# Pool-engine halving-tree row reductions split by level and interleaved with the embedding gathers in the Pool instruction order

A Trainium2 kernel in raw Bass, reviewed for correctness before it was run.

## The reference

~~~python
import numpy as np
import jax
import jax.numpy as jnp
def _softmax(x, axis=-1):
    return jax.nn.softmax(x, axis=axis)
def _gelu(x):
    return jax.nn.gelu(x, approximate=True)
def _silu(x):
    return jax.nn.silu(x)
def _sigmoid(x):
    return jax.nn.sigmoid(x)
def _layernorm(x, axis=-1, eps=1e-05):
    m = jnp.mean(x, axis=axis, keepdims=True)
    v = jnp.var(x, axis=axis, keepdims=True)
    return (x - m) / jnp.sqrt(v + eps)
def _scatter_add(tgt, idx, src, axis=0):
    return tgt.at[idx].add(src)
def _segment_sum(src, seg, n):
    return jax.ops.segment_sum(src, seg, n)
kernel_name = 'mk_dlrm_tower_d1_rec_r8_158832'
def setup_inputs(seed: int=0):
    np.random.seed(seed)
    _w = jnp.asarray
    def _rec_inputs():
        import jax
        import jax.numpy as jnp
        _tk = jax.random.key(seed)
        dense_ctx = jax.random.normal(jax.random.fold_in(_tk, 190), (2048, 16), jnp.float32)
        ids = jnp.stack([jax.random.randint(jax.random.fold_in(_tk, 200 + f), (2048,), 0, v, jnp.int32) for f, v in enumerate([125000, 1000, 12500, 1000, 125000, 1250, 125000, 1250, 1000, 1000, 1000, 1000, 1000, 1000, 1000, 1250, 1250, 12500, 1000, 1000, 1250, 1000, 1000, 1250, 12500, 12500, 12500, 1250, 1000, 1000, 12500, 1250, 12500, 1250, 1250, 1250, 1250, 1250, 1250, 1250])], axis=1)
        tbl_0 = 0.05 * jax.random.normal(jax.random.fold_in(_tk, 500 + 0), (125000, 64), jnp.float32)
        tbl_1 = 0.05 * jax.random.normal(jax.random.fold_in(_tk, 500 + 1), (1000, 64), jnp.float32)
        tbl_2 = 0.05 * jax.random.normal(jax.random.fold_in(_tk, 500 + 2), (12500, 64), jnp.float32)
        tbl_3 = 0.05 * jax.random.normal(jax.random.fold_in(_tk, 500 + 3), (1000, 64), jnp.float32)
        tbl_4 = 0.05 * jax.random.normal(jax.random.fold_in(_tk, 500 + 4), (125000, 64), jnp.float32)
        tbl_5 = 0.05 * jax.random.normal(jax.random.fold_in(_tk, 500 + 5), (1250, 64), jnp.float32)
        tbl_6 = 0.05 * jax.random.normal(jax.random.fold_in(_tk, 500 + 6), (125000, 64), jnp.float32)
        tbl_7 = 0.05 * jax.random.normal(jax.random.fold_in(_tk, 500 + 7), (1250, 64), jnp.float32)
        tbl_8 = 0.05 * jax.random.normal(jax.random.fold_in(_tk, 500 + 8), (1000, 64), jnp.float32)
        tbl_9 = 0.05 * jax.random.normal(jax.random.fold_in(_tk, 500 + 9), (1000, 64), jnp.float32)
        tbl_10 = 0.05 * jax.random.normal(jax.random.fold_in(_tk, 500 + 10), (1000, 64), jnp.float32)
        tbl_11 = 0.05 * jax.random.normal(jax.random.fold_in(_tk, 500 + 11), (1000, 64), jnp.float32)
        tbl_12 = 0.05 * jax.random.normal(jax.random.fold_in(_tk, 500 + 12), (1000, 64), jnp.float32)
        tbl_13 = 0.05 * jax.random.normal(jax.random.fold_in(_tk, 500 + 13), (1000, 64), jnp.float32)
        tbl_14 = 0.05 * jax.random.normal(jax.random.fold_in(_tk, 500 + 14), (1000, 64), jnp.float32)
        tbl_15 = 0.05 * jax.random.normal(jax.random.fold_in(_tk, 500 + 15), (1250, 64), jnp.float32)
        tbl_16 = 0.05 * jax.random.normal(jax.random.fold_in(_tk, 500 + 16), (1250, 64), jnp.float32)
        tbl_17 = 0.05 * jax.random.normal(jax.random.fold_in(_tk, 500 + 17), (12500, 64), jnp.float32)
        tbl_18 = 0.05 * jax.random.normal(jax.random.fold_in(_tk, 500 + 18), (1000, 64), jnp.float32)
        tbl_19 = 0.05 * jax.random.normal(jax.random.fold_in(_tk, 500 + 19), (1000, 64), jnp.float32)
        tbl_20 = 0.05 * jax.random.normal(jax.random.fold_in(_tk, 500 + 20), (1250, 64), jnp.float32)
        tbl_21 = 0.05 * jax.random.normal(jax.random.fold_in(_tk, 500 + 21), (1000, 64), jnp.float32)
        tbl_22 = 0.05 * jax.random.normal(jax.random.fold_in(_tk, 500 + 22), (1000, 64), jnp.float32)
        tbl_23 = 0.05 * jax.random.normal(jax.random.fold_in(_tk, 500 + 23), (1250, 64), jnp.float32)
        tbl_24 = 0.05 * jax.random.normal(jax.random.fold_in(_tk, 500 + 24), (12500, 64), jnp.float32)
        tbl_25 = 0.05 * jax.random.normal(jax.random.fold_in(_tk, 500 + 25), (12500, 64), jnp.float32)
        tbl_26 = 0.05 * jax.random.normal(jax.random.fold_in(_tk, 500 + 26), (12500, 64), jnp.float32)
        tbl_27 = 0.05 * jax.random.normal(jax.random.fold_in(_tk, 500 + 27), (1250, 64), jnp.float32)
        tbl_28 = 0.05 * jax.random.normal(jax.random.fold_in(_tk, 500 + 28), (1000, 64), jnp.float32)
        tbl_29 = 0.05 * jax.random.normal(jax.random.fold_in(_tk, 500 + 29), (1000, 64), jnp.float32)
        tbl_30 = 0.05 * jax.random.normal(jax.random.fold_in(_tk, 500 + 30), (12500, 64), jnp.float32)
        tbl_31 = 0.05 * jax.random.normal(jax.random.fold_in(_tk, 500 + 31), (1250, 64), jnp.float32)
        tbl_32 = 0.05 * jax.random.normal(jax.random.fold_in(_tk, 500 + 32), (12500, 64), jnp.float32)
        tbl_33 = 0.05 * jax.random.normal(jax.random.fold_in(_tk, 500 + 33), (1250, 64), jnp.float32)
        tbl_34 = 0.05 * jax.random.normal(jax.random.fold_in(_tk, 500 + 34), (1250, 64), jnp.float32)
        tbl_35 = 0.05 * jax.random.normal(jax.random.fold_in(_tk, 500 + 35), (1250, 64), jnp.float32)
        tbl_36 = 0.05 * jax.random.normal(jax.random.fold_in(_tk, 500 + 36), (1250, 64), jnp.float32)
        tbl_37 = 0.05 * jax.random.normal(jax.random.fold_in(_tk, 500 + 37), (1250, 64), jnp.float32)
        tbl_38 = 0.05 * jax.random.normal(jax.random.fold_in(_tk, 500 + 38), (1250, 64), jnp.float32)
        tbl_39 = 0.05 * jax.random.normal(jax.random.fold_in(_tk, 500 + 39), (1250, 64), jnp.float32)
        _rk = jax.random.fold_in(_tk, 7)
        W_top1 = 0.0354441 * jax.random.normal(jax.random.fold_in(_tk, 801), (796, 512), jnp.float32)
        W_top2 = 0.0441942 * jax.random.normal(jax.random.fold_in(_tk, 802), (512, 256), jnp.float32)
        W_top3 = 0.0625 * jax.random.normal(jax.random.fold_in(_tk, 803), (256, 1), jnp.float32)
        b_top1 = jnp.zeros((512,), jnp.float32)
        b_top2 = jnp.zeros((256,), jnp.float32)
        return (dense_ctx, ids, tbl_0, tbl_1, tbl_2, tbl_3, tbl_4, tbl_5, tbl_6, tbl_7, tbl_8, tbl_9, tbl_10, tbl_11, tbl_12, tbl_13, tbl_14, tbl_15, tbl_16, tbl_17, tbl_18, tbl_19, tbl_20, tbl_21, tbl_22, tbl_23, tbl_24, tbl_25, tbl_26, tbl_27, tbl_28, tbl_29, tbl_30, tbl_31, tbl_32, tbl_33, tbl_34, tbl_35, tbl_36, tbl_37, tbl_38, tbl_39, W_top1, b_top1, W_top2, b_top2, W_top3)
    dense_ctx, ids, tbl_0, tbl_1, tbl_2, tbl_3, tbl_4, tbl_5, tbl_6, tbl_7, tbl_8, tbl_9, tbl_10, tbl_11, tbl_12, tbl_13, tbl_14, tbl_15, tbl_16, tbl_17, tbl_18, tbl_19, tbl_20, tbl_21, tbl_22, tbl_23, tbl_24, tbl_25, tbl_26, tbl_27, tbl_28, tbl_29, tbl_30, tbl_31, tbl_32, tbl_33, tbl_34, tbl_35, tbl_36, tbl_37, tbl_38, tbl_39, W_top1, b_top1, W_top2, b_top2, W_top3 = _rec_inputs()
    def _L0_rec_setup():
        import jax, jax.numpy as jnp
        import numpy as np
        def _pair_indices(num_fields):
            i_idx, j_idx = np.triu_indices(num_fields, k=1)
            return (jnp.asarray(i_idx), jnp.asarray(j_idx))
        key = jax.random.key(seed)
        k1, k2 = jax.random.split(key)
        B, F, D = (256, 40, 64)
        P = F * (F - 1) // 2
        x = jax.random.normal(k1, (B, F, D), dtype=jnp.float32)
        W = jax.random.normal(k2, (P, D, D), dtype=jnp.float32) * (1.0 / np.sqrt(D))
        return {'x': x, 'W': W}
    _L0_rec_all = _L0_rec_setup()
    _L0_rec_in = {k: v for k, v in _L0_rec_all.items() if k in ('W',)}
    del _L0_rec_all
    return {'dense_ctx': dense_ctx, 'ids': ids, 'tbl_0': tbl_0, 'tbl_1': tbl_1, 'tbl_2': tbl_2, 'tbl_3': tbl_3, 'tbl_4': tbl_4, 'tbl_5': tbl_5, 'tbl_6': tbl_6, 'tbl_7': tbl_7, 'tbl_8': tbl_8, 'tbl_9': tbl_9, 'tbl_10': tbl_10, 'tbl_11': tbl_11, 'tbl_12': tbl_12, 'tbl_13': tbl_13, 'tbl_14': tbl_14, 'tbl_15': tbl_15, 'tbl_16': tbl_16, 'tbl_17': tbl_17, 'tbl_18': tbl_18, 'tbl_19': tbl_19, 'tbl_20': tbl_20, 'tbl_21': tbl_21, 'tbl_22': tbl_22, 'tbl_23': tbl_23, 'tbl_24': tbl_24, 'tbl_25': tbl_25, 'tbl_26': tbl_26, 'tbl_27': tbl_27, 'tbl_28': tbl_28, 'tbl_29': tbl_29, 'tbl_30': tbl_30, 'tbl_31': tbl_31, 'tbl_32': tbl_32, 'tbl_33': tbl_33, 'tbl_34': tbl_34, 'tbl_35': tbl_35, 'tbl_36': tbl_36, 'tbl_37': tbl_37, 'tbl_38': tbl_38, 'tbl_39': tbl_39, 'W_top1': W_top1, 'b_top1': b_top1, 'W_top2': W_top2, 'b_top2': b_top2, 'W_top3': W_top3, 'L0_rec_W': _L0_rec_in['W']}
def reference(dense_ctx, ids, tbl_0, tbl_1, tbl_2, tbl_3, tbl_4, tbl_5, tbl_6, tbl_7, tbl_8, tbl_9, tbl_10, tbl_11, tbl_12, tbl_13, tbl_14, tbl_15, tbl_16, tbl_17, tbl_18, tbl_19, tbl_20, tbl_21, tbl_22, tbl_23, tbl_24, tbl_25, tbl_26, tbl_27, tbl_28, tbl_29, tbl_30, tbl_31, tbl_32, tbl_33, tbl_34, tbl_35, tbl_36, tbl_37, tbl_38, tbl_39, W_top1, b_top1, W_top2, b_top2, W_top3, L0_rec_W):
    import jax
    import jax.numpy as jnp
    def _L0_rec_ref(x, W):
        import jax, jax.numpy as jnp
        import numpy as np
        def _pair_indices(num_fields):
            i_idx, j_idx = np.triu_indices(num_fields, k=1)
            return (jnp.asarray(i_idx), jnp.asarray(j_idx))
        B, F, D = x.shape
        i_idx, j_idx = _pair_indices(F)
        vi = x[:, i_idx, :]
        vj = x[:, j_idx, :]
        viW = jnp.einsum('bpd,pde->bpe', vi, W)
        out = jnp.einsum('bpe,bpe->bp', viW, vj)
        return out
    e = jnp.stack([tbl_0[ids[:, 0]], tbl_1[ids[:, 1]], tbl_2[ids[:, 2]], tbl_3[ids[:, 3]], tbl_4[ids[:, 4]], tbl_5[ids[:, 5]], tbl_6[ids[:, 6]], tbl_7[ids[:, 7]], tbl_8[ids[:, 8]], tbl_9[ids[:, 9]], tbl_10[ids[:, 10]], tbl_11[ids[:, 11]], tbl_12[ids[:, 12]], tbl_13[ids[:, 13]], tbl_14[ids[:, 14]], tbl_15[ids[:, 15]], tbl_16[ids[:, 16]], tbl_17[ids[:, 17]], tbl_18[ids[:, 18]], tbl_19[ids[:, 19]], tbl_20[ids[:, 20]], tbl_21[ids[:, 21]], tbl_22[ids[:, 22]], tbl_23[ids[:, 23]], tbl_24[ids[:, 24]], tbl_25[ids[:, 25]], tbl_26[ids[:, 26]], tbl_27[ids[:, 27]], tbl_28[ids[:, 28]], tbl_29[ids[:, 29]], tbl_30[ids[:, 30]], tbl_31[ids[:, 31]], tbl_32[ids[:, 32]], tbl_33[ids[:, 33]], tbl_34[ids[:, 34]], tbl_35[ids[:, 35]], tbl_36[ids[:, 36]], tbl_37[ids[:, 37]], tbl_38[ids[:, 38]], tbl_39[ids[:, 39]]], axis=1)
    z = _L0_rec_ref(e, L0_rec_W)
    z = z.reshape(z.shape[0], -1)
    h = jnp.concatenate([z, dense_ctx], axis=1)
    h = jnp.maximum(h @ W_top1 + b_top1, 0.0)
    h = jnp.maximum(h @ W_top2 + b_top2, 0.0)
    y = h @ W_top3
    return y
_drawn_inputs = setup_inputs
def setup_inputs(seed=0):
    import zlib
    import numpy as np
    out = dict(_drawn_inputs(seed))
    spreads = {'b_top1': (0.0, 0.1), 'b_top2': (0.0, 0.1)}
    factors = {}
    for name, (base, spread) in spreads.items():
        noise = np.random.default_rng([zlib.crc32(name.encode()), seed]).standard_normal(out[name].shape)
        drawn = base * np.exp(spread * noise) if base else spread * noise
        out[name] = jnp.asarray(drawn.astype(out[name].dtype))
    for name, factor in factors.items():
        out[name] = (out[name] * factor).astype(out[name].dtype)
    return out
~~~

## The kernel before

This version passed the check below.

Parts that the change does not touch are left out, as marked.

~~~python
import concourse.bass as bass
from concourse import mybir
from contextlib import ExitStack
import itertools
BATCH, FIELDS, DIM = 2048, 40, 64
PAIRS = FIELDS * (FIELDS - 1) // 2
DENSE, H1, H2 = 16, 512, 256
P = 128
CB = 512
CHUNKS = BATCH // CB
SUB = CB // P
T = FIELDS // 2
FT = 4
FF = 2 * FT
KEPT = 6
MORE = range(2 * FT, 2 * KEPT)
FIRST_X = 30
XS = range(FIRST_X, FIRST_X + (T - 2 * FT) // 2)
KIND = (0, 0, 1, 1)
ROW_REST = 4
ROW_RING = 3
REDUCE_LAG = 3
VECTOR_RING = 3
VECTOR_EVERY = 5
VECTOR_SPACE = 10
POOL_RING = 2
POOL_EVERY = (4, 4, 4, 2)
LEVELS = (32, 16, 8, 4, 2, 1)
MADE = (2, 3)
MADE_FIELDS = range(2 * MADE[0], 2 * MADE[1] + 2)
CHOICES, CHOICE_ROWS = 8, 125
TABLE_PARTS = ((0, 112), (112, CHOICE_ROWS))
FIELD_ORDER = [0, 1, 2, 3, 8, 9, 10, 11, 4, 5, 6, 7] + list(range(12, FIELDS))
TILE = 32
TILES = P // TILE
SUMB = 2
PRING = 6
LAG = 4
UBUF = 3
GRING = 3
SLOT = 4
WRING = 7
PIECE_RING = 3
HUBS = (FT, KEPT)
SWAPS = (T, T + 1)
HUB_OF = dict(zip(SWAPS, HUBS))
ROLES = {FT: KEPT, FT + 1: KEPT + 1, KEPT: FT, KEPT + 1: FT + 1, SWAPS[0]: SWAPS[1]}
EARLY = 9
SINGLE = range(4, 10)
EARLY_EVERY = 2
ZTWO = 2
EMB_RING = 12
TSTEPS = T // 2
M1, M2 = H1 // P, H2 // P
TOP_GROUPS = M1 + M2 + 1
TOP_FIRST = 20
TOP_EVERY = 19
TURN_LAG = 8
HOLD = 2
TRANSPOSE_LEAD = 2
LANDING = (11, 17, 18, 18)
FIRST_PART = 44
FIRST_STEPS = 2
CHUNK_STEPS = {1: (115, 3.9), 2: (277, 4.9), 3: (477, 4.9)}
POOL_FROM = 275
# ... lines 66 to 97 left out
RUNS = {0: (((6, 0, 5), (4, 5, 6), (6, 6, 8)), ((7, 0, 6), (5, 6, 8))),
        1: (((4, 0, 4), (2, 4, 5), (0, 5, 6), (2, 6, 8)), ((5, 0, 4), (3, 4, 6), (1, 6, 8)))}
AGAINST = {0: range(FF), 1: [f % FT for f in range(FF)]}
# ... lines 101 to 104 left out
ROW_TILES = list(range(FT, T)) + [0, 1]
ALL_ROWS = ROW_TILES + list(XS)
def runs_of(t):
    return RUNS[t] if t in RUNS else tuple(((2 * t + h, 0, FF),) for h in (0, 1))
def row_pairs(t):
    out, seen = [], set()
    for runs in runs_of(t):
        for at, first, last in runs:
            for f in AGAINST.get(t, range(FF))[first:last]:
                new = f != at and (at, f) not in seen and (f, at) not in seen and (t not in RUNS or f < at or f == at + 1)
                seen.add((at, f))
                out.append((at, f) if new else None)
    return out
# ... lines 118 to 131 left out
COLUMN_STEPS = [make_columns(kind) for kind in (0, 1)]
ROW_STEPS = [make_row_steps(kind) for kind in (0, 1)]
N_COLUMNS = [len(x) for x in COLUMN_STEPS]
PARTS = 2
def make_whole(kind):
    steps, rows = [], list(ROW_STEPS[kind])
    count = len(rows)
    every = (N_COLUMNS[kind] - ROW_REST) / count
    for m, step in enumerate(COLUMN_STEPS[kind]):
        while rows and m >= (count - len(rows)) * every:
            assert max(tiles_used(rows[0])) <= max(max(tiles_used(x)) for x in COLUMN_STEPS[kind][:m + 1])
# ... lines 143 to 160 left out
def spread(columns, rows):
    every = (len(columns) + 1) / (len(rows) + 1)
    out = []
    for m in range(len(columns) + 1):
        count = len(rows) if m == len(columns) else min(len(rows), int((m + 1) / every))
        out += rows[sum(x[0] == "row" for x in out):count]
        out += columns[m:m + 1]
    return out
FIRST = make_first()
N = len(FIRST)
STEPS = [FIRST] + [make_whole(kind) for kind in KIND[1:]]
assert all(len(x) == N for x in STEPS)
COLUMNS = [[n for n, s in enumerate(steps) if s[0] != "row"] for steps in STEPS]
ROWS = [[n for n, s in enumerate(steps) if s[0] == "row"] for steps in STEPS]
COLUMN_COUNT = [N_COLUMNS[kind] for kind in KIND]
assert [len(x) for x in COLUMNS] == COLUMN_COUNT
COLUMNS_BEFORE = [sum(COLUMN_COUNT[:c]) for c in range(CHUNKS)]
GROUPS = 2
LAST_GROUP = GROUPS - 1
ROW_BLOCK = 2 * GROUPS
ROW_BLOCKS = -(-len(ALL_ROWS) * 2 * FF // P)
ZG = ROW_BLOCK + ROW_BLOCKS
H2_BLOCK = 2
DENSE_AT = len(ROW_TILES) * 2 * FF
def parts(c):
    return range(PARTS) if c == 0 else range(1)
def samples(c, q):
    width = CB // len(parts(c))
    return slice(q * width, (q + 1) * width)
def blocks_of(c, q):
    count = SUB // len(parts(c))
# ... lines 192 to 196 left out
STREAMS = stream(CHUNKS - 1, 0) + 1
assert all(count % SLOT == 0 for count in N_COLUMNS)
STREAM_KINDS = [KIND[c] for c in range(CHUNKS) for _ in parts(c)]
SLOTS = [(kind, x) for kind in STREAM_KINDS for x in range(N_COLUMNS[kind] // SLOT)]
FIRST_SLOT = [sum(N_COLUMNS[kind] // SLOT for kind in STREAM_KINDS[:x]) for x in range(STREAMS)]
# ... lines 202 to 216 left out
PIECES = make_pieces()
PIECE = {x: i for i, x in enumerate(PIECES)}
def piece_of(c, n):
    return PIECE[stream(c, part_of(c, n)), STEPS[c][n][1]]
SLOT_DONE = {slot_of(c, n): c * N + n for c in range(CHUNKS) for n in COLUMNS[c]}
PIECE_DONE = {piece_of(c, n): c * N + n for c in range(CHUNKS) for n in ROWS[c]}
# ... lines 223 to 226 left out
LOADS = make_loads()
Z_FIRST = (0, P // 2)
# ... lines 229 to 243 left out
PLACES = [make_places(kind) for kind in (0, 1)]
Z_LAST = {}
for kind in (0, 1):
    for m, sums in enumerate(PLACES[kind]):
        for h, e, bank, cg, r in sums:
            Z_LAST[kind, group_at(m), bank, cg] = m, h, e
ROWS_SUMMED = max(TILE * cg + r + 1 for m, sums in enumerate(PLACES[1]) if group_at(m) for _, _, _, cg, r in sums)
FREE_ROWS = P - ROWS_SUMMED
# ... lines 252 to 254 left out
def make_batches():
    out = []
    for c in range(CHUNKS):
        width = len(parts(c))
        batches = []
        for q in parts(c):
            for g in range(GROUPS):
                end = Z_FIRST[g + 1] if g < LAST_GROUP else COLUMN_COUNT[c]
                for m in range(Z_FIRST[g], end, SUMB * width):
                    batches.append((q, g, range(m, min(m + SUMB * width, end))))
        out.append(batches)
    return out
BATCHES = make_batches()
SUMS_BEFORE = [sum(len(BATCHES[x]) for x in range(c)) for c in range(CHUNKS)]
# ... lines 269 to 271 left out
PRODUCT_SUMMED = {}
# ... lines 273 to 276 left out
Z_GROUPS = {}
for c in range(CHUNKS):
    for j, (q, g, _) in enumerate(BATCHES[c]):
        Z_GROUPS[c, g, q] = j
Z_ORDER = list(Z_GROUPS)
TOPS = [(1, m) for m in range(M1)] + [(2, m) for m in range(M2)] + [(3, 0)]
assert len(TOPS) == TOP_GROUPS
def make_needs():
    needs = {}
    for c in range(CHUNKS):
        for n, s in enumerate(STEPS[c]):
            for t in tiles_used(s):
                needs.setdefault((c, part_of(c, n), t // 2), n)
    return needs
NEEDS = make_needs()
def make_emb_last():
    out = {}
    for c in range(CHUNKS):
        for n, step in enumerate(STEPS[c]):
            for t in tiles_used(step):
                out[c, t // 2] = c * N + n
    return out
EMB_LAST = make_emb_last()
# ... lines 300 to 306 left out
def issue_step(c, q, f, s):
# ... lines 308 to 315 left out
    steady = begin + every * f
    return max(1, int(min(in_time, steady)))
def tiles_at(c, t, q):
    return range(t, t + (1 if (c, q) == (0, 0) and t in SINGLE else 2))
# ... lines 320 to 329 left out
TRANSPOSES = make_transposes()
TURN_OF = {(c, x, q): n for n, (c, t, q) in enumerate(TRANSPOSES) for x in tiles_at(c, t, q)}
def turned(c, step, q):
    return max(TURN_OF[c, t, q] for t in tiles_used(step))
def make_transpose_steps():
    out = []
    for c, t, q in TRANSPOSES:
        i = t // 2
        need = c * N + min(n for n, s in enumerate(STEPS[c]) if part_of(c, n) == q and {*tiles_at(c, t, q)} & {*tiles_used(s)})
        if c == 0 and q == 0:
            at = max(need - TRANSPOSE_LEAD, 0)
        else:
            issued = issue_step(c, q, 4 * i + 3, blocks_of(c, q)[-1])
            at = min(need - TRANSPOSE_LEAD, issued + LANDING[c])
            if emb_before(c, i) is not None:
                at = max(at, emb_before(c, i) + 2)
# ... lines 346 to 348 left out
TRANSPOSE_STEPS = make_transpose_steps()
# ... lines 350 to 357 left out
TOP_STEPS = make_top_steps()
def make_reducers():
# ... lines 360 to 365 left out
    on_pool = set()
    for c, every in enumerate(POOL_EVERY):
        others = [x for x in rows if x >= POOL_FROM and x // N == c and x not in on_vector]
        on_pool.update(others[every - 1::every])
    return [x for x in rows if x not in on_vector and x not in on_pool], sorted(on_vector), sorted(on_pool)
ON_SCALAR, ON_VECTOR, ON_POOL = make_reducers()
def make_gathers():
    order, rings, counts = [], {}, {}
    filled = {}
    for c in range(CHUNKS):
        for q in parts(c):
            for t in range(T):
                if (c, q) == (0, 0) and t in MADE:
                    continue
                place = ("first", t)
                if t >= KEPT:
                    rings[c, q, t] = len(rings)
                    place = ("ring", rings[c, q, t] % GRING)
                filled[place] = filled.get(place, 0) + 2 * len(blocks_of(c, q))
                counts[c, q, t] = filled[place]
                order.append((c, q, t))
    return order, rings, counts
GATHERS, RING_USE, GATHERED = make_gathers()
RING_ORDER = list(RING_USE)
def make_order():
# ... lines 391 to 400 left out
    for c in range(CHUNKS):
        for n in range(N):
# ... lines 403 to 409 left out
            if n in ROWS[c]:
                at = c * N + n
                visits = [x for x in TOP_STEPS if at < x <= at + VECTOR_SPACE and x // N == c]
                reduces.append((min(visits) - 1 if at in ON_VECTOR and visits else at + REDUCE_LAG, c, n))
                reduces.sort()
            while reduces and reduces[0][0] <= c * N + n:
                _, at, r = reduces.pop(0)
                out.append(("reduce", at, r))
                if c * N + n >= at * N + ROWS[at][-1] and not any(x[1] == at for x in reduces):
                    turns += [(c * N + n + (x + 1) * TURN_LAG, at, x) for x in (0, 1)]
            while turns and turns[0][0] <= c * N + n:
                out.append(("turn",) + turns.pop(0)[1:])
            while sums and sums[0][0] * N + COLUMNS[sums[0][0]][last_product(*sums[0])] + LAG <= c * N + n:
                add_sum()
    out += [("reduce", at, r) for _, at, r in reduces]
    while sums:
        add_sum()
    if reduces:
        turns += [(0, CHUNKS - 1, x) for x in (0, 1)]
    out += [("turn",) + turn[1:] for turn in turns]
    out += [("top", CHUNKS - 1, group) for group in range(TOP_GROUPS)]
    return out
def make_room(order):
    out, held, ahead = [], [], []
    for i, o in enumerate(order):
        if o[0] == "reduce" and o[1] * N + o[2] in ON_SCALAR:
            steps, j = 0, i + 1
            while j < len(order) and steps < HOLD and order[j][0] not in ("transpose", "top", "turn", "copy z"):
                steps += order[j][0] == "pairs"
                j += 1
            if held or j < len(order) and steps < HOLD and order[j][0] != "turn":
                held.append(o)
                continue
        if o[0] == "turn":
            out += held
            held = []
        out.append(o)
        if o[0] in ("transpose", "top", "copy z") and (i + 1 == len(order) or order[i + 1][0] != "top"):
            out += held
            held = []
    return out + held
ORDER = make_room(make_order())
def make_pool_order():
    out = [(issue_step(c, q, 2 * t + e, s), "gather", c, q, t, e, s)
           for c, q, t in GATHERS for e in (0, 1) for s in blocks_of(c, q)]
    for x in ON_POOL:
        place = max([i for i, o in enumerate(out) if o[0] <= x + 1], default=-1) + 1
        out.insert(place, (x + 1, "reduce", x))
    return [o[1:] for o in out]
POOL_ORDER = make_pool_order()
USES = [o for o in ORDER if o[0] in ("pairs", "transpose", "back", "turn", "top")]
BUFFER = {o: i % UBUF for i, o in enumerate(USES)}
BEFORE = {o: USES[i - UBUF] if i >= UBUF else None for i, o in enumerate(USES)}
Z_COPIES = [o[1:] if o[0] == "copy z" else (o[1], ROW_BLOCK + 2 * o[2], 0) for o in ORDER if o[0] in ("copy z", "turn")]
Z_COPY = {x: i + 1 for i, x in enumerate(Z_COPIES)}
def pair_tower(nc, ids, first_ids, tables, w_pairs, w_rows, dense, dense_rows, w1, b1, w2, b2, w3, y):
    f32 = mybir.dt.float32
    i32, u32 = mybir.dt.int32, mybir.dt.uint32
    ALU = mybir.AluOpType
    ACT = mybir.ActivationFunctionType
    ctx = ExitStack()
    with ctx:
        def sb(name, shape, dt=f32):
            return ctx.enter_context(nc.sbuf_tensor(name, shape, dt))
        def sem(name):
            return ctx.enter_context(nc.semaphore(name))
        weights = sb("weights", [P, WRING, SLOT, P])
        row_weights = sb("row_weights", [P, PIECE_RING, FF * DIM])
        index = sb("index", [P, CHUNKS * SUB * FIELDS], i32)
        first_fields = sb("first_fields", [P, 2, SUB, FF * DIM])
        more_fields = sb("more_fields", [P, 2, SUB, len(MORE) * DIM])
        gathered = sb("gathered", [P, GRING, SUB, P])
        emb = sb("emb", [P, 2 * EMB_RING, CB])
        emb_swap = sb("emb_swap", [P, 2, CB])
        prod = sb("prod", [P, PRING, 2, CB])
        row_prod = sb("row_prod", [P, ROW_RING, 2, FF * DIM])
        row_prod_p = sb("row_prod_p", [P, POOL_RING, 2, FF * DIM])
        row_prod_v = sb("row_prod_v", [P, VECTOR_RING, 2, FF * DIM])
        row_sums = sb("row_sums", [P, 2, SUB, ROW_BLOCKS * P])
        z = sb("z", [P, ZG + ZTWO, CB])
        h1 = sb("h1", [P, M1, CB])
        h2 = z[:, H2_BLOCK:H2_BLOCK + M2, :]
        ysb = h1[:, 0, 0:P]
        w12s = sb("w12s", [P, 2, ZG, P])
        w3s = sb("w3s", [P, M2, TILE])
        b1s = sb("b1s", [P, M1])
        b2s = sb("b2s", [P, M2])
        ident = sb("ident", [P, P])
        numbers = sb("numbers", [P, CHOICES], i32)
        number_floats = sb("number_floats", [P, CHOICES])
        made_tables = h1
        made_ids = z[:, 4:6, :].bitcast(i32)
        id_floats = z[:, 6:8, :]
        band = sb("band", [P, 2 * TILE - 1])
        ones = sb("ones", [1, P])
        u = ctx.enter_context(nc.psum_tensor("u", [P, UBUF, 2, CB], f32))
        zacc = ctx.enter_context(nc.psum_tensor("zacc", [P, 2, CB], f32))
# ... lines 507 to 530 left out
        rows_reduced_v = sem("rows_reduced_v")
        rows_reduced_p = sem("rows_reduced_p")
        halved = sem("halved")
        rows_turned = sem("rows_turned")
        u_ready = sem("u_ready")
        prod_ready = sem("prod_ready")
        sums_done = sem("sums_done")
        z_copied = sem("z_copied")
# ... lines 539 to 553 left out
        def _(sp):
            first = len(blocks_of(0, 0)) * FIELDS
            sp.dma_start(index[:, 0:first], ids[:, 0:first]).then_inc(index_loaded, 16)
            for i in (0, 1):
                load_table(sp, i)
            for i, (kind, x) in enumerate(LOADS):
                if i == WRING + PIECE_RING:
                    sp.dma_start(index[:, first:], ids[:, first:]).then_inc(rest_loaded, 16)
                if kind == "slot":
                    if x >= WRING:
                        sp.wait_ge(u_ready, SLOT_DONE[x - WRING] + 1)
                    sp.dma_start(weights[:, x % WRING, :, :], w_pairs[given_slot(x), :, :, :]).then_inc(w_loaded[x % WRING], 16)
                else:
                    if x >= PIECE_RING:
                        sp.wait_ge(u_ready, PIECE_DONE[x - PIECE_RING] + 1)
                    sp.dma_start(row_weights[:, x % PIECE_RING, :], w_rows[ALL_ROWS.index(PIECES[x][1]), :, :]
                                 ).then_inc(piece_loaded[x % PIECE_RING], 16)
        @block.gpsimd
        def _(pool):
            pool.memset(ident[:, :], 0.0).then_inc(ident_made, 1)
            pool.wait_ge(ident_made, 1)
            pool.affine_select(out=ident[:, :], in_=ident[:, :], compare_op=ALU.not_equal, fill=1.0, base=0,
                               pattern=[[-1, P]], channel_multiplier=1).then_inc(ident_made, 1)
            pool.iota(numbers[:, :], pattern=[[1, CHOICES]], base=0, channel_multiplier=CHOICES).then_inc(numbers_made, 1)
            pool.wait_ge(index_loaded, 16)
            def gather(c, q, t, e, s):
                first = e == 0 and s == blocks_of(c, q)[0]
                if first and (c, q, t) == (0, 1, 0):
                    pool.wait_ge(rest_loaded, 16)
                if first and t < KEPT:
                    if c >= 2 and t == 0:
                        pool.wait_ge(prod_ready, (c - 2) * N + ROWS[c - 2][-1] + 1)
                    if c >= 2:
                        pool.wait_ge(rows_transposed, TURN_OF[c - 2, t, len(parts(c - 2)) - 1] + 1)
                elif first and RING_USE[c, q, t] >= GRING:
                    at, part, tile = RING_ORDER[RING_USE[c, q, t] - GRING]
                    pool.wait_ge(rows_transposed, TURN_OF[at, tile, part] + 1)
                if issue_step(c, q, 2 * t + e, s):
                    pool.wait_ge(prod_ready, issue_step(c, q, 2 * t + e, s))
                col = (c * SUB + s) * FIELDS + 2 * t + e
                if t < KEPT:
                    to = kept(c, s, t)[:, e * DIM:(e + 1) * DIM]
                    done = first_gathered[t]
                else:
                    to = gathered[:, RING_USE[c, q, t] % GRING, s, e * DIM:(e + 1) * DIM]
                    done = rows_gathered[RING_USE[c, q, t] % GRING]
                pool.indirect_dma_start(
                    out=to, out_offset=None, in_=tables[2 * t + e],
                    in_offset=bass.IndirectOffsetOnAxis(ap=index[:, col:col + 1].bitcast(u32), axis=0),
                ).then_inc(done, 16)
            def reduce_row(at):
                c, n = divmod(at, N)
                r = ON_POOL.index(at)
                pool.wait_ge(prod_ready, at + 1)
                if c >= 2 and at == min(x for x in ON_POOL if x >= c * N):
                    pool.wait_ge(rows_turned, 2 * (c - 1))
                _, t, s = STEPS[c][n]
                q = 2 * ALL_ROWS.index(t) * FF
                x = row_prod_p[:, r % POOL_RING, :, :].rearrange("p h (f d) -> p (h f) d", d=DIM)
                for i, width in enumerate(LEVELS):
                    if i:
                        pool.wait_ge(halved, r * (len(LEVELS) - 1) + i)
                    last = i == len(LEVELS) - 1
                    to = row_sums[:, c % 2, s, q:q + 2 * FF].unsqueeze(2) if last else x[:, :, 0:width]
                    nc.gpsimd.tensor_tensor(to, x[:, :, 0:width], x[:, :, width:2 * width], ALU.add
                                            ).then_inc(rows_reduced_p if last else halved, 1)
            for o in POOL_ORDER:
                if o[0] == "gather":
                    gather(*o[1:])
                else:
                    reduce_row(o[1])
        @block.scalar
        def _(act):
            act.dma_start(made_ids[0:1, :, :], first_ids).then_inc(ids_loaded, 16)
            for i in (2, 3):
                load_table(act, i)
            act.dma_start(w3s[:, :, :], w3).then_inc(small_loaded, 16)
            act.dma_start(b1s[:, :], b1).then_inc(small_loaded, 16)
            act.dma_start(b2s[:, :], b2).then_inc(small_loaded, 16)
            def load_w12(x):
                c, group = divmod(x, TOP_GROUPS - 1)
                if group < M1:
                    act.dma_start(w12s[:, x % 2, :, :], w1[KIND[c], group, :, :, :]).then_inc(w12_loaded[x % 2], 16)
                else:
                    act.dma_start(w12s[:, x % 2, 0:M1, :], w2[group - M1, :, :, :]).then_inc(w12_loaded[x % 2], 16)
            def load_dense(c):
                if not KIND[c]:
                    act.dma_start(row_sums[:, c % 2, :, DENSE_AT:DENSE_AT + DENSE], dense[:, c * SUB:(c + 1) * SUB, :]
                                  ).then_inc(dense_loaded[c], 16)
            load_dense(0)
            load_dense(1)
            def copy_emb(c, t, q, o):
                act.wait_ge(rows_transposed, TURN_OF[c, t, q] + 1)
                i = t // 2
                if emb_before(c, i) is not None:
                    act.wait_ge(prod_ready, emb_before(c, i) + 1)
                at = samples(c, q)
                hub = HUBS[KIND[c]]
                if hub in tiles_at(c, t, q):
                    if c >= 2:
                        act.wait_ge(prod_ready, (c - 1) * N)
                    for h in (0, 1):
                        to, of = slice((1 - h) * DIM, (2 - h) * DIM), slice(h * DIM, (h + 1) * DIM)
                        nc.scalar.activation(emb_swap[to, c % 2, at], u[of, BUFFER[o], hub - t, at], ACT.Copy)
                first, count = emb_at(c, t), len(tiles_at(c, t, q))
                nc.scalar.activation(emb[:, first:first + count, at], u[:, BUFFER[o], 0:count, at], ACT.Copy
                                     ).then_inc(emb_ready, 1)
            def copy_back(o):
                act.wait_ge(rows_back, 1)
                at = blocks_of(0, 0)
                nc.scalar.activation(first_fields[:, 0, at.start:at.stop, MADE[0] * P:(MADE[1] + 1) * P],
                                     u[:, BUFFER[o], 0:len(at), 0:len(MADE) * P], ACT.Copy).then_inc(fields_made, 1)
            def copy_z(c, g, q):
                act.wait_ge(sums_done, SUMS_BEFORE[c] + Z_GROUPS[c, g, q] + 1)
                free_z(c, 2 * g)
                at = samples(c, q)
# ... lines 670 to 675 left out
            def copy_turned(c, x, o):
                act.wait_ge(rows_turned, 2 * c + x + 1)
                first = ROW_BLOCK + 2 * x
                free_z(c, first)
# ... lines 680 to 687 left out
            def reduce_rows(c, n):
                act.wait_ge(prod_ready, c * N + n + 1)
                r = ON_SCALAR.index(c * N + n)
                if c >= 2 and c * N + n == min(x for x in ON_SCALAR if x >= c * N):
                    act.wait_ge(rows_turned, 2 * (c - 1))
                _, t, s = STEPS[c][n]
                slot = r % ROW_RING
                for h in (0, 1):
                    for f in range(FF):
                        q = (2 * ALL_ROWS.index(t) + h) * FF + f
                        x = row_prod[:, slot, h, f * DIM:(f + 1) * DIM]
                        last = nc.scalar.activation(x, x, ACT.Copy, accum_out=row_sums[:, c % 2, s, q:q + 1])
                last.then_inc(rows_reduced, 1)
            def copy_top(c, group, o):
# ... lines 702 to 708 left out
                if layer < 3:
                    to, bias = (h1, b1s) if layer == 1 else (h2, b2s)
                    to = to[:, m, :]
                    if layer == 1 and not KIND[c]:
                        to = to.rearrange("p (h s) -> p h s", h=2)
                        acc = u[:, BUFFER[o], :, 0:CB // 2]
                    nc.scalar.activation(to, acc, ACT.Relu, bias=bias[:, m:m + 1]).then_inc(top_copied, 1)
                    next_load = c * (TOP_GROUPS - 1) + group + 2
                    if next_load < CHUNKS * (TOP_GROUPS - 1):
# ... lines 718 to 725 left out
            for o in ORDER:
# ... lines 727 to 733 left out
                elif o[0] == "copy z":
                    copy_z(o[1], o[2], o[3])
                elif o[0] == "reduce" and o[1] * N + o[2] in ON_SCALAR:
                    reduce_rows(o[1], o[2])
                elif o[0] == "turn":
# ... lines 739 to 743 left out
        def _(dve):
            dve.memset(band[:, :], 0.0).then_inc(band_made, 1)
            dve.wait_ge(band_made, 1)
            dve.memset(band[:, TILE - 1:TILE], 1.0).then_inc(band_made, 1)
            dve.memset(row_sums[:, :, :, DENSE_AT + DENSE:(ROW_BLOCKS - 1) * P + DIM], 0.0).then_inc(sums_cleared, 1)
            dve.memset(ones[:, :], 1.0).then_inc(floats_made, 1)
            dve.wait_ge(numbers_made, 1)
# ... lines 751 to 760 left out
            def multiply(c, n, o):
# ... lines 762 to 765 left out
                if step[0] == "row":
# ... lines 767 to 770 left out
                    else:
                        x = first_fields[:, c % 2, s:s + 1, :].broadcast_to([P, 2, FF * DIM])
                    if c * N + n in ON_VECTOR:
                        r = ON_VECTOR.index(c * N + n)
                        result = row_prod_v[:, r % VECTOR_RING, :, :]
                        if r >= VECTOR_RING:
                            dve.wait_ge(rows_reduced_v, r - VECTOR_RING + 1)
                    elif c * N + n in ON_POOL:
                        r = ON_POOL.index(c * N + n)
                        result = row_prod_p[:, r % POOL_RING, :, :]
                        if r >= POOL_RING:
                            dve.wait_ge(rows_reduced_p, r - POOL_RING + 1)
                    else:
                        r = ON_SCALAR.index(c * N + n)
                        result = row_prod[:, r % ROW_RING, :, :]
                        if r >= ROW_RING:
                            dve.wait_ge(rows_reduced, r - ROW_RING + 1)
                    if n == min(x for x in ROWS[c] if part_of(c, x) == q):
                        for t in range(FT):
                            if (c, q, t) in GATHERED:
                                dve.wait_ge(first_gathered[t], GATHERED[c, q, t] * 16)
                            else:
                                dve.wait_ge(fields_made, 1)
                    if t in XS and n == min(x for x in ROWS[c] if STEPS[c][x][1] in XS):
                        for tile in range(FT, KEPT):
                            dve.wait_ge(first_gathered[tile], GATHERED[c, q, tile] * 16)
                    if len(x.shape) == len(products.shape) and x.shape[1] == 4:
                        result = result.rearrange("p h (i s) -> p (h i) s", i=2)
                    nc.vector.tensor_tensor(result, products, x, ALU.mult).then_inc(prod_ready, 1)
                    return
                m = COLUMNS[c].index(n)
# ... lines 802 to 805 left out
                if step[0] == "two":
                    width = CB // PARTS
                    at = samples(c, q)
                    t, last = (emb_at(c, banks_of(x)[0]) for x in step[1:3])
                    if step[1][0] == "half":
                        x = emb[:, t:t + 4, at].rearrange("p (i h) s -> p h i s", h=2)
                        products = products.rearrange("p h (i s) -> p h i s", s=width)
                        result = result.rearrange("p h (i s) -> p h i s", s=width)
                    elif t == last:
                        x = emb[:, t:t + 1, at].broadcast_to([P, 4, width])
                        products = products.rearrange("p h (i s) -> p (h i) s", s=width)
                        result = result.rearrange("p h (i s) -> p (h i) s", s=width)
                    else:
                        x = emb[:, t:last + 1:last - t, at].unsqueeze(1).broadcast_to([P, 2, 2, width])
                        products = products.rearrange("p h (i s) -> p h i s", s=width)
                        result = result.rearrange("p h (i s) -> p h i s", s=width)
                else:
                    t = emb_at(c, banks_of(step)[0])
                    if step[0] == "half":
                        x = emb[:, t:t + 2, :]
                    else:
                        x = emb[:, t:t + 1, :].broadcast_to([P, 2, CB])
                nc.vector.tensor_tensor(result, products, x, ALU.mult).then_inc(prod_ready, 1)
            def reduce_row(c, n):
                dve.wait_ge(prod_ready, c * N + n + 1)
                if c >= 2 and c * N + n == min(x for x in ON_VECTOR if x >= c * N):
                    dve.wait_ge(rows_turned, 2 * (c - 1))
                _, t, s = STEPS[c][n]
                q = 2 * ALL_ROWS.index(t) * FF
                x = row_prod_v[:, ON_VECTOR.index(c * N + n) % VECTOR_RING, :, :].rearrange("p h (f d) -> p (h f) d", d=DIM)
                nc.vector.tensor_reduce(row_sums[:, c % 2, s, q:q + 2 * FF], x,
                                        mybir.AxisListType.X, ALU.add).then_inc(rows_reduced_v, 1)
            for o in ORDER:
                if o[0] == "pairs":
                    multiply(o[1], o[2], o)
                elif o[0] == "reduce" and o[1] * N + o[2] in ON_VECTOR:
                    reduce_row(o[1], o[2])
        @block.tensor
        def _(pe):
            def buffer_free(o):
# ... lines 846 to 848 left out
                if last[0] == "pairs":
                    pe.wait_ge(prod_ready, last[1] * N + last[2] + 1)
                elif last[0] == "transpose":
                    pe.wait_ge(emb_ready, TURN_OF[last[1:]] + 1)
# ... lines 853 to 858 left out
            def transpose_step(c, first, q, b):
                for h, t in enumerate(tiles_at(c, first, q)):
                    if t < KEPT:
                        pe.wait_ge(first_gathered[t], GATHERED[c, q, t] * 16)
# ... lines 863 to 869 left out
            def make_step(b):
# ... lines 871 to 874 left out
                for i in (0, 1):
                    pe.wait_ge(tables_loaded[i], 2 * len(TABLE_PARTS) * 16)
                width = CB // PARTS
                for k in range(CHOICES):
                    pe.wait_ge(choices_made, k + 1)
                    for i in range(len(MADE_FIELDS)):
                        h, e = divmod(i, 2)
                        last = nc.tensor.matmul(u[e * DIM:(e + 1) * DIM, b, h, 0:width],
                                                made_tables[0:CHOICE_ROWS, i, k * DIM:(k + 1) * DIM],
                                                prod[0:CHOICE_ROWS, k % PRING, h, e * width:(e + 1) * width],
                                                start=(k == 0), stop=(k == CHOICES - 1))
                    if k < CHOICES - 1:
                        last.then_inc(choices_read, 1)
                last.then_inc(rows_transposed, 1)
            def back_step(b):
                pe.wait_ge(emb_ready, TURN_OF[0, MADE[0], 0] + 1)
                for s, (h, t) in itertools.product(blocks_of(0, 0), enumerate(MADE)):
                    last = nc.tensor.transpose(u[:, b, s, h * P:(h + 1) * P], emb[:, emb_at(0, t), s * P:(s + 1) * P],
                                               ident[:, :])
                last.then_inc(rows_back, 1)
            seen = set()
            def pair_step(c, n, b):
                step = STEPS[c][n]
                q = part_of(c, n)
                if step[0] == "row":
                    x = piece_of(c, n)
                    if ("piece", x) not in seen:
                        seen.add(("piece", x))
                        pe.wait_ge(piece_loaded[x % PIECE_RING], (x // PIECE_RING + 1) * 16)
                else:
                    x = slot_of(c, n)
                    if ("slot", x) not in seen:
                        seen.add(("slot", x))
                        pe.wait_ge(w_loaded[x % WRING], (x // WRING + 1) * 16)
                last = turned(c, step, q)
                if ("turned", last) not in seen:
                    seen.add(("turned", last))
                    pe.wait_ge(emb_ready, last + 1)
                if step[0] == "row":
# ... lines 914 to 923 left out
                columns = step[1:3] if step[0] == "two" else [step]
                for i, part in enumerate(columns):
                    unit = (column_of(c, n) + i) % SLOT
                    to = samples(c, i) if step[0] == "two" else slice(0, CB)
                    for h, g in itertools.product((0, 1), range(TILES)):
                        half = slice(h * DIM, (h + 1) * DIM)
                        of = slice(g * TILE, (g + 1) * TILE)
                        t = moving(part, h, g * TILE // DIM)
                        y = emb_swap[half, c % 2, samples(c, q)] if t in HUB_OF else emb[half, emb_at(c, t), samples(c, q)]
                        last = nc.tensor.matmul(u[of, b, h, to], weights[half, x % WRING, unit, of], y, start=True, stop=True)
                last.then_inc(u_ready, 1)
            def sum_step(c, j):
                q, g, columns = BATCHES[c][j]
                pe.wait_ge(prod_ready, c * N + COLUMNS[c][last_product(c, j)] + 1)
                before = Z_ORDER.index((c, g, q)) - 1
                if before >= 0 and (j == 0 or BATCHES[c][j - 1][:2] != (q, g)):
# ... lines 940 to 949 left out
            def turn_rows(c, x, b):
                pe.wait_ge(rows_reduced, reduced_in(c, ON_SCALAR))
                pe.wait_ge(rows_reduced_v, reduced_in(c, ON_VECTOR))
                if reduced_in(c, ON_POOL):
                    pe.wait_ge(rows_reduced_p, reduced_in(c, ON_POOL))
                if x == 1 and not KIND[c]:
                    pe.wait_ge(dense_loaded[c], 16)
                for g in range(2 - x):
                    first = (2 * x + g) * P
                    rows = P if x == 0 or KIND[c] else DIM
                    for s in range(SUB):
                        last = nc.tensor.transpose(u[0:rows, b, g, s * P:(s + 1) * P],
                                                   row_sums[:, c % 2, s, first:first + rows], ident[:, :])
                last.then_inc(rows_turned, 1)
            def top_group(c, group, b):
                layer, m = TOPS[group]
# ... lines 966 to 1030 left out
def kernel(**inputs):
# ... lines 1032 to 1036 left out
    def given(name, a):
        a = np.ascontiguousarray(a)
        arrays[name] = a
        return nc.dram_tensor(name, a.shape, mybir.dt.from_np(a.dtype), kind="ExternalInput").ap()
# ... lines 1041 to 1083 left out
    y = nc.dram_tensor("y", (BATCH, 1), mybir.dt.float32, kind="ExternalOutput").ap()
# ... lines 1085 to 1088 left out
~~~

## The change

The Pool engine issues the indirect gathers and also reduces some row products with a six-level halving tree, where each level waits for the one before it. The change makes each level its own entry in `POOL_ORDER` and places the levels two positions apart, so that a gather is issued between consecutive levels. The wait on `halved` then overlaps with descriptor generation, and a reduction no longer holds up the gathers behind it. The arithmetic, buffers and semaphores stay as they were.

~~~diff
--- before.py
+++ after.py
@@ -453,9 +453,10 @@
     out = [(issue_step(c, q, 2 * t + e, s), "gather", c, q, t, e, s)
            for c, q, t in GATHERS for e in (0, 1) for s in blocks_of(c, q)]
     for x in ON_POOL:
         place = max([i for i, o in enumerate(out) if o[0] <= x + 1], default=-1) + 1
-        out.insert(place, (x + 1, "reduce", x))
+        for i in range(len(LEVELS)):
+            out.insert(min(place + 2 * i, len(out)), (x + 1, "reduce", x, i))
     return [o[1:] for o in out]
 POOL_ORDER = make_pool_order()
 USES = [o for o in ORDER if o[0] in ("pairs", "transpose", "back", "turn", "top")]
 BUFFER = {o: i % UBUF for i, o in enumerate(USES)}
@@ -600,29 +601,30 @@
                 pool.indirect_dma_start(
                     out=to, out_offset=None, in_=tables[2 * t + e],
                     in_offset=bass.IndirectOffsetOnAxis(ap=index[:, col:col + 1].bitcast(u32), axis=0),
                 ).then_inc(done, 16)
-            def reduce_row(at):
+            def reduce_row(at, i):
                 c, n = divmod(at, N)
                 r = ON_POOL.index(at)
-                pool.wait_ge(prod_ready, at + 1)
-                if c >= 2 and at == min(x for x in ON_POOL if x >= c * N):
-                    pool.wait_ge(rows_turned, 2 * (c - 1))
+                if i == 0:
+                    pool.wait_ge(prod_ready, at + 1)
+                    if c >= 2 and at == min(x for x in ON_POOL if x >= c * N):
+                        pool.wait_ge(rows_turned, 2 * (c - 1))
+                else:
+                    pool.wait_ge(halved, r * (len(LEVELS) - 1) + i)
                 _, t, s = STEPS[c][n]
                 q = 2 * ALL_ROWS.index(t) * FF
                 x = row_prod_p[:, r % POOL_RING, :, :].rearrange("p h (f d) -> p (h f) d", d=DIM)
-                for i, width in enumerate(LEVELS):
-                    if i:
-                        pool.wait_ge(halved, r * (len(LEVELS) - 1) + i)
-                    last = i == len(LEVELS) - 1
-                    to = row_sums[:, c % 2, s, q:q + 2 * FF].unsqueeze(2) if last else x[:, :, 0:width]
-                    nc.gpsimd.tensor_tensor(to, x[:, :, 0:width], x[:, :, width:2 * width], ALU.add
-                                            ).then_inc(rows_reduced_p if last else halved, 1)
+                width = LEVELS[i]
+                last = i == len(LEVELS) - 1
+                to = row_sums[:, c % 2, s, q:q + 2 * FF].unsqueeze(2) if last else x[:, :, 0:width]
+                nc.gpsimd.tensor_tensor(to, x[:, :, 0:width], x[:, :, width:2 * width], ALU.add
+                                        ).then_inc(rows_reduced_p if last else halved, 1)
             for o in POOL_ORDER:
                 if o[0] == "gather":
                     gather(*o[1:])
                 else:
-                    reduce_row(o[1])
+                    reduce_row(o[1], o[2])
         @block.scalar
         def _(act):
             act.dma_start(made_ids[0:1, :, :], first_ids).then_inc(ids_loaded, 16)
             for i in (2, 3):
~~~

## The check

The check is the build for the chip, then a run in the instruction-level simulator with its race detector on. The run must end, and the outputs must be finite and agree with the reference within bounds. The ways it can end:

A. it passes
B. a data race: two accesses to the same memory (SBUF, PSUM or DRAM) that nothing orders, a PSUM bank conflict among them
C. a semaphore race: a wait that different increments can meet, or an increment or clear that is not ordered with a wait and can change what the wait sees
D. deadlock or hang: instructions wait on each other for ever, whether the build finds the cycle, the simulator stops, or the run times out
E. NaN or inf turns up in an output or on the way
F. wrong values: finite, but they differ from the reference by more than the check allows
G. a read of memory that was never written or still holds another tile's data, or an access out of bounds
H. the build refuses the kernel: no space, an operand or instruction that the hardware rules do not allow, or a check of the builder such as low-precision accumulation
I. the chip stops the program with an error

## The review, before the run

**Order of the levels.** The six inserts go to `place + 2 * i`, capped at `len(out)`, so the levels of one row stay in order. For the next row, `place` follows the last entry whose key is at most `x + 1`. Earlier reductions carry smaller keys, so rows never interleave with each other. `halved` therefore still counts as `r * (len(LEVELS) - 1) + i` expects: five increments per row, with the sixth level on `rows_reduced_p`. Safe.

**Data hazards.** Level 0 waits on `prod_ready` and, for the first Pool row of chunk 2 and of chunk 3, on `rows_turned`. Later levels wait on `halved`. The gathers write other buffers. `row_prod_p` slots are freed by `rows_reduced_p`, which comes from the last level as before. Shapes, the `unsqueeze(2)` output, dtypes and summation order are unchanged. Safe.

**Pool queue against VectorE.** This place deserves the least trust. Pool is in order, so level 5 of row `r` now sits behind gathers that used to follow the whole reduction. Each gather can wait on `pool.wait_ge(prod_ready, issue_step(...))`. VectorE produces `prod_ready`, but before the product two Pool rows later it stops at `dve.wait_ge(rows_reduced_p, r - POOL_RING + 1)` with `POOL_RING = 2`. The needed condition is that every gather ahead of level 5 of row `r` has an issue step of at most `ON_POOL[r + 2]`.

**Step counts.**
- Kind 0 has 72 row steps covering 284 pairs and 124 columns. Kind 1 has 96 row steps covering 380 pairs and 100 columns. `N` is 196, and chunk 3 starts at step 588.
- Chunk 3 gathers run at `477 + 4.9 * f`, four per field. The first gathers of fields 23 to 39 issue at 589, 594, 599, 604, 609, 614, 619, 624, up to 668. They overlap the start of chunk 3's rows.

**Chunks 1 and 2.** `POOL_EVERY` is 4. Pool rows are on average about 13 and 10 steps apart, and `ON_POOL[r + 2]` is 16 or more steps away. Five gathers span at most about ten steps. Safe. The last Pool rows of these chunks also seem to finish before `turn_rows`.

**Chunk 3.** `POOL_EVERY` is 2 and rows come every two steps. Part of `make_reducers` is not shown. If it gives VectorE one row in five, Pool rows average five steps apart and `ON_POOL[r + 2]` is about `x + 10`. Each reduction uses five gather positions, but only about 4.1 gathers fall due in five steps. Each row must start after the previous row's level 5, so the reductions slide later against the gathers.

With Pool rows at 590, 594, 600, 604, 610, 614, 620:
- Row 590: level 5 follows the first gather of field 25 (599). The limit is 600, so it holds.
- Row 594: level 5 follows two gathers of field 26 (604). The limit is 604, so it just holds. The first of these also waits on `rows_transposed` for a tile whose transpose is near step 607. With `UBUF = 3`, PE may need product 604 first, which is already a possible cycle.
- Row 600: passes field 27 (609), limit 610.
- Row 604: finishes after all of field 28 (614), limit 614.
- Row 610: passes all of field 29 and the first gather of field 30 (624). The limit is 620.

At row 610, Pool waits for `prod_ready >= 624` before it can issue level 5. VectorE cannot multiply step 620 until that level increments `rows_reduced_p`. Neither moves, and PE and ScalarE then stall behind VectorE. Fewer rows on VectorE would bring Pool rows closer together and make this worse. A different phase only moves the row at which it happens. An escape needs roughly six steps per Pool row, or `in_time` pulling these gathers much earlier.

The old order issued all six levels before any of these later gathers, so it had no such dependency.

**Tail.** Once the gathers run out, the capped inserts append the levels consecutively. Safe.

Chances: A 0.13, B 0.02, C 0.01, D 0.80, E 0.005, F 0.015, G 0.01, H 0.005, I 0.005.

Forecast: D

## The result

The version deadlocked.

~~~text
DeadlockException: Deadlock detected!
simulate(): machine quiescent with 6 timeline(s) still parked — deadlock:
  core 0 I-20603: parked on SemWait { wait: SyncWait { sync_type: semaphore, id: 149, ant_name: Some("prod_ready"), wait_mode: sem_ge_imm, wait_value: Some(603), wait_reg: None }, receive_overhead_ns: 12 }
  core 0 I-3188: parked on SemWait { wait: SyncWait { sync_type: semaphore, id: 149, ant_name: Some("prod_ready"), wait_mode: sem_ge_imm, wait_value: Some(603), wait_reg: None }, receive_overhead_ns: 8 }
  core 0 I-469: parked on SemWait { wait: SyncWait { sync_type: semaphore, id: 148, ant_name: Some("u_ready"), wait_mode: sem_ge_imm, wait_value: Some(611), wait_reg: None }, receive_overhead_ns: 0 }
  core 0 I-6746: parked on SemWait { wait: SyncWait { sync_type: semaphore, id: 141, ant_name: Some("rows_transposed"), wait_mode: sem_ge_imm, wait_value: Some(49), wait_reg: None }, receive_overhead_ns: 4 }
  core 0 I-9714: parked on SemWait { wait: SyncWait { sync_type: semaphore, id: 145, ant_name: Some("rows_reduced_p"), wait_mode: sem_ge_imm, wait_value: Some(28), wait_reg: None }, receive_overhead_ns: 7 }
  core 0 I-9717: parked on DeviceAcquire { device: Engine { engine: DVE, component: WAIT_STAGE }, role: OTHER, parts: DeviceParts { mask: 65535, mode: 0 } }
  Core 0: DVE waits for PL, PL waits for DVE.
  Core 0: DVE is stuck at I-9714 (TensorTensor, kernel.py:801): rows_reduced_p (Sem145) is 27 and must be >= 28. PL I-3191 (TensorTensor, kernel.py:620) would add 1, but comes 2 instructions after I-3188, where PL is stuck; 35 more instructions would add to it.
  Core 0: PL is stuck at I-3188 (RegisterMove, just before kernel.py:601): prod_ready (Sem149) is 602 and must be >= 603. DVE I-9714 (TensorTensor, kernel.py:801) would add 1, but DVE is stuck at it; 181 more instructions would add to it.
  Core 0: ACT is stuck at I-6746 (EventSemaphore, just before kernel.py:661): rows_transposed (Sem141) is 48 and must be >= 49. PE I-20631 (Matmult, kernel.py:870) would add 1, but comes 25 instructions after I-20603, where PE is stuck; 4 more instructions would add to it.
  Core 0: PE is stuck at I-20603 (EventSemaphore, just before kernel.py:935): prod_ready (Sem149) is 602 and must be >= 603. DVE I-9714 (TensorTensor, kernel.py:801) would add 1, but DVE is stuck at it; 181 more instructions would add to it.
  Core 0: SP is stuck at I-469 (DMACopy, kernel.py:570): u_ready (Sem148) is 605 and must be >= 611. PE I-20611 (Matmult, kernel.py:935) would add 1, but comes 8 instructions after I-20603, where PE is stuck; 178 more instructions would add to it.
~~~

## The repair

A later version passed the same check. Against the failing version:

~~~diff
--- before.py
+++ after.py
@@ -20,18 +20,19 @@
 ROW_REST = 4
 ROW_RING = 3
 REDUCE_LAG = 3
 VECTOR_RING = 3
 VECTOR_EVERY = 5
 VECTOR_SPACE = 10
 POOL_RING = 2
 POOL_EVERY = (4, 4, 4, 2)
 LEVELS = (32, 16, 8, 4, 2, 1)
+LEVEL_SPACE = 3
 MADE = (2, 3)
 MADE_FIELDS = range(2 * MADE[0], 2 * MADE[1] + 2)
 CHOICES, CHOICE_ROWS = 8, 125
 TABLE_PARTS = ((0, 112), (112, CHOICE_ROWS))
 FIELD_ORDER = [0, 1, 2, 3, 8, 9, 10, 11, 4, 5, 6, 7] + list(range(12, FIELDS))
 TILE = 32
 TILES = P // TILE
 SUMB = 2
 PRING = 6
@@ -449,19 +450,22 @@
             held = []
     return out + held
 ORDER = make_room(make_order())
 def make_pool_order():
     out = [(issue_step(c, q, 2 * t + e, s), "gather", c, q, t, e, s)
            for c, q, t in GATHERS for e in (0, 1) for s in blocks_of(c, q)]
     for x in ON_POOL:
         place = max([i for i, o in enumerate(out) if o[0] <= x + 1], default=-1) + 1
         for i in range(len(LEVELS)):
-            out.insert(min(place + 2 * i, len(out)), (x + 1, "reduce", x, i))
+            out.insert(place, (x + 1, "reduce", x, i))
+            place += 1
+            if place < len(out) and out[place][0] <= x + LEVEL_SPACE:
+                place += 1
     return [o[1:] for o in out]
 POOL_ORDER = make_pool_order()
 USES = [o for o in ORDER if o[0] in ("pairs", "transpose", "back", "turn", "top")]
 BUFFER = {o: i % UBUF for i, o in enumerate(USES)}
 BEFORE = {o: USES[i - UBUF] if i >= UBUF else None for i, o in enumerate(USES)}
 Z_COPIES = [o[1:] if o[0] == "copy z" else (o[1], ROW_BLOCK + 2 * o[2], 0) for o in ORDER if o[0] in ("copy z", "turn")]
 Z_COPY = {x: i + 1 for i, x in enumerate(Z_COPIES)}
 def pair_tower(nc, ids, first_ids, tables, w_pairs, w_rows, dense, dense_rows, w1, b1, w2, b2, w3, y):
     f32 = mybir.dt.float32
~~~

## Which parts matter

Each of these was run through the same check:

- only the part of the repair at lines 29 to 29 (from `MADE = (2, 3)`) of the failing version: deadlocked, as before

## Why

The fault is the line `out.insert(min(place + 2 * i, len(out)), (x + 1, "reduce", x, i))` in `make_pool_order`. It puts each level of a row's halving tree one gather further down the Pool order, and it never looks at the step that gather waits for. Pool issues in order, so the last level, the only one that raises `rows_reduced_p`, now stands behind gathers that used to follow the whole reduction.

The code order on the two engines is:

- **Pool:** first the gather (kernel.py:601), which waits on `prod_ready` for its `issue_step`. After it comes the last level of the row (kernel.py:620), which adds to `rows_reduced_p`.
- **VectorE:** first `dve.wait_ge(rows_reduced_p, r - POOL_RING + 1)` for a product that reuses a `row_prod_p` slot. After it comes the multiply that adds to `prod_ready`.

The tool's numbers fit this.

1. `prod_ready` is 602, so VectorE is at global step 602.
2. Its wait for 28 gives `r = 29` with `POOL_RING = 2`, so `ON_POOL[29]` is 602. VectorE needs the slot that row 27 holds.
3. `rows_reduced_p` is 27, so rows 0 to 26 have finished. The TensorTensor I-3191, which would make it 28, is the last level of row 27.
4. That instruction comes two instructions after I-3188, where Pool waits for `prod_ready` to reach 603. Only the multiply of step 602 can bring that about.

VectorE therefore waits for Pool's last level, and the gather ahead of that level waits for VectorE. A gather between levels must have an issue step of at most `ON_POOL[r + 2]`. Here 603 exceeds 602 by one.

The step length of 196 is confirmed by the message: 602 + 1 + 181 = 784, which is four chunks.

The other engines stand behind step 602. PE waits for the same `prod_ready` value of 603. SP waits for `u_ready` and ACT for `rows_transposed`, both of which PE would raise after the point where it is stuck. The `halved` and data hazards play no part.

The repair replaces the fixed stride. A level is inserted, and one gather is passed only if `out[place][0] <= x + LEVEL_SPACE`, with `LEVEL_SPACE = 3`. From there on, the remaining levels of the row stand before the first following gather with a larger key.

This suffices for the issue-step waits on `prod_ready`; the key does not cover the `rows_transposed` wait that a gather can also have. Chunk 3 has the densest spacing and takes every second row of `others`, so two Pool rows on is at least four row steps later. Hence `ON_POOL[r + 2]` is at least `x + 4`, and a gather waiting for `x + 3` needs no product that the slot blocks. Across the boundary into chunk 3, `others[every - 1::every]` gives the same bound. This is a cure, because this circular order no longer exists; no wait was weakened.

The constant by itself does nothing: the run with only that line deadlocked as before. The rewritten loop is the part that acts, and it needs the constant to be defined.

The evidence leaves some points open. The step of row 27 is not printed. It is also unclear how much earlier rows, whose last levels had slid past later gathers, pushed row 27 down. The value 603 is not the integer part of `477 + 4.9 * f` for any field, so `issue_step` took it from something not visible. Whether a larger `POOL_RING` alone would have been enough was not run.

## On a chip

It would hang on a chip as well: two in-order engines each wait for a semaphore increment that stands behind the other's wait, and the run would end in a timeout. This rests on the code and on the Trainium skill's "Debugging Trainium Hangs" page, which names an unsatisfiable set of semaphore waits as a usual cause of a kernel hang; no chip run was made.

## The review in hindsight

The forecast was right, and so was the cause. The step that decided it was: "The needed condition is that every gather ahead of level 5 of row `r` has an issue step of at most `ON_POOL[r + 2]`." The run broke exactly that condition, with 603 against 602.

The worked schedule did not hit the real place. It had Pool rows at "590, 594, 600, 604, 610, 614, 620" and put the cycle at a gather of 624 against step 620. The run has a Pool row at 602 and stopped there, one step over the limit. The review did say that "A different phase only moves the row at which it happens", and the row list and `in_time` depend on lines that are left out.

The possible cycle it noted through `rows_transposed` is not the one the tool reports: Pool was parked on `prod_ready`. The closing of the `halved` counts and of the buffer hazards stands.

## What to carry to other kernels

When work on an in-order engine is split and interleaved with other instructions, list every wait that now stands ahead of the instruction that signals completion. Compare each such wait with the furthest point the consumer can reach before it needs that signal, which the ring depth fixes. Interleaving by position ignores this bound; interleaving by the step each instruction waits for can respect it. Check the densest part of the schedule, where the ring gives the least room.
